# A change to a kernel

A Trainium2 kernel in raw Bass. Each change is traced through the code before it is run; then its result is given, and at the end why.

## The inputs

From the reference program:

~~~python
kernel_name = 'mk_adaln_d1_jaxref_r4_3edea1'
~~~

The reference program's inputs, by name, type and shape:

~~~text
L0_attn_x: float32 [8, 1024, 256]
L0_attn_Wq: float32 [256, 256]
L0_attn_bq: float32 [256]
L0_attn_Wk: float32 [256, 256]
L0_attn_bk: float32 [256]
L0_attn_Wv: float32 [256, 256]
L0_attn_bv: float32 [256]
L0_attn_Wp: float32 [256, 256]
L0_attn_bp: float32 [256]
L0_ffn_wqkv: float32 [2, 256, 1536]
L0_ffn_q_scale: float32 [2, 64]
L0_ffn_k_scale: float32 [2, 64]
L0_ffn_wo: float32 [2, 512, 256]
L0_ffn_ln_g: float32 [2, 256]
L0_ffn_ln_b: float32 [2, 256]
L0_ffn_w1: float32 [2, 256, 1364]
L0_ffn_b1: float32 [2, 1364]
L0_ffn_w2: float32 [2, 682, 256]
L0_ffn_b2: float32 [2, 256]
L0_c: float32 [8, 256]
L0_wmod: float32 [256, 1536]
~~~

## The kernel

This version passes the check below. Parts that the changes do not touch are left out, as marked.

~~~python
from contextlib import ExitStack
import numpy as np
import concourse.bass as bass
from concourse import mybir
F32 = mybir.dt.float32
F32R = mybir.dt.float32r
BF16 = mybir.dt.bfloat16
I32 = mybir.dt.int32
ALU = mybir.AluOpType
ACT = mybir.ActivationFunctionType
AX = mybir.AxisListType
P = 128
B, T, C = 8, 1024, 256
# ... lines 14 to 17 left out
MASKED = -1e30
# ... lines 19 to 78 left out
        self.sem, self.per, self.by, self.seen = sems.enter_context(nc.semaphore(name)), per, by, 0
# ... lines 80 to 86 left out
        self.eng, self.i, self.seen = eng, i, 0
# ... lines 88 to 101 left out
def modulation_stage(nc, sems, c_in, wmod, mod_dram):
    with ExitStack() as ctx:
        sb = lambda name, shape, dt=F32: ctx.enter_context(nc.sbuf_tensor(name, shape, dt))
# ... lines 105 to 118 left out
        ident_made = sems.enter_context(nc.semaphore("m_ident_made"))
# ... lines 120 to 137 left out
        def _(pool):
            pool.memset(ident[:, :], 0.0).then_inc(ident_made, 1)
            pool.wait_ge(ident_made, 1)
            pool.affine_select(out=ident[:, :], in_=ident[:, :], compare_op=ALU.not_equal, fill=1.0,
                               base=0, pattern=[[-1, B]], channel_multiplier=1).then_inc(ident_made, 1)
# ... lines 143 to 185 left out
NSTEP = len(STEPS1)
LAST = G1 - 1
UNIT_AT = ((5, 1), (3, 0), (2, 0), (0, 0), (5, 0), (4, 0), (1, 0), (4, 1), (7, 1), (7, 0), (6, 1), (6, 0))
UNITS = [(t, piece, pair) for t, piece in UNIT_AT for pair in range(2)]
assert sorted(UNIT_AT) == [(t, piece) for t in range(TB) for piece in range(t // 4 + 1)]
NUNIT = len(UNITS)
PER_STEP = NUNIT // NSTEP
UNIT_LEAD = 4
def units_at(g, n):
    k = PER_STEP * (n + UNIT_LEAD)
    group, k = (g + 1, k) if k < NUNIT else (g + 2, k - NUNIT)
    return [(group % G1, k + j, group // G1) for j in range(PER_STEP)]
PREP_AT = {(1, 0): [("xT", 0), ("xT", 1)]}
for _n, (_m, _half) in enumerate((m, half) for m in (0, CK, 1, CK + 1) for half in range(2)):
    PREP_AT[1, 1 + _n] = [("qk", _m, _half)]
for _q, _at in enumerate(((3, 7), (3, 9), (3, 10), (0, 0))):
    PREP_AT[_at] = [("v", _q)]
MATRICES = (0, CK, 1, CK + 1)
AFTER_AT = {(0, 3): [("yT", 0), ("yT", 1)]}
for _q in range(4):
    AFTER_AT[0, 4 + _q] = [("wp", _q)]
def stream_of(what):
    return {"s": "s", "u": "u", "xT": "prep", "qk": "prep", "v": "prep", "yT": "after", "wp": "after"}[what[0]]
def step_fills(g, n, ahead, mode):
    units = [(("u", group, k), ahead + later) for group, k, later in units_at(g, n) if mode != "closing" or later == 0]
    fills = [(("s", g, n, 0), ahead)] + units[:1] + [(("s", g, n, 1), ahead)] + units[1:]
    if mode == "body":
        fills += [(what, ahead if g == 0 else 1) for what in PREP_AT.get((g, n), [])]
        fills += [(what, 0) for what in AFTER_AT.get((g, n), [])]
    return fills
def fill_orders():
    in_order = lambda table: [what for at in sorted(table, key=lambda at: ((at[0] - 1) % G1, at[1])) for what in table[at]]
    later_groups = [(g, n) for g in range(1, G1) for n in range(NSTEP)]
    body = [x for g, n in later_groups for x in step_fills(g, n, 0, "body")]
    body += [x for n in range(NSTEP) for x in step_fills(0, n, 1, "body")]
    lead = [(what, 0) for what in in_order(PREP_AT)] + [(("u", 0, k), 0) for k in range(NUNIT)]
    lead += [(("u", 1, k), 0) for k in range(PER_STEP * UNIT_LEAD)]
    lead += [x for n in range(NSTEP) for x in step_fills(0, n, 0, "lead")]
    closing = [x for g, n in later_groups for x in step_fills(g, n, 0, "closing")]
    closing += [(what, 0) for what in in_order(AFTER_AT)]
    return {"lead": lead, "body": body, "closing": closing}
NSLOT = 3
ORDERS = fill_orders()
SLOT_OF = {what: n % NSLOT for n, (what, _) in enumerate(ORDERS["body"])}
def fill_counts():
    groups_first = lambda what: (what[1], what[2:]) if what[0] in "su" else (0, ())
    seen, counts = {}, {}
    for what, _ in sorted(ORDERS["body"], key=lambda x: groups_first(x[0]) if x[0][0] in "su" else (0, ())):
        key = stream_of(what), SLOT_OF[what]
        counts[what] = seen.get(key, 0)
        seen[key] = counts[what] + 1
    return counts, seen
COUNT_OF, FILLS_OF = fill_counts()
def fills_before():
    before = {}
    for mode, order in ORDERS.items():
        last = {} if mode == "lead" else {SLOT_OF[what]: (what, at - 1) for what, at in ORDERS["body"]}
        for what, at in order:
            before[mode, what] = last.get(SLOT_OF[what])
            last[SLOT_OF[what]] = (what, at)
    return before
FILL_BEFORE = fills_before()
def attention_stage(nc, sems, x_in, w_in, b_in, mod_dram, x1_dram, f_dram, parts_unused, max_unused, turns):
    with ExitStack() as ctx:
        sb = lambda name, shape, dt=F32: ctx.enter_context(nc.sbuf_tensor(name, shape, dt))
        ps = lambda name, shape, dt=F32: ctx.enter_context(nc.psum_tensor(name, shape, dt))
        sig = lambda name, per, by=1: Signal(sems, nc, name, per, by)
        plain = lambda name: sems.enter_context(nc.semaphore(name))
        NW = 4
        NT = len(TERMS_Q)
        parts_dram = [nc.dram_tensor(f"a_parts_{n}", (2, C, T), F32, kind="Internal").ap() for n in "qk"]
        w_hi = sb("a_w_hi", [P, CK, NW, C], F32R)
        w_lo = sb("a_w_lo", [P, CK, NW, C], F32R)
        b_qk = sb("a_b_qk", [P, 2, CK])
        b_v = sb("a_b_v", [P, 1, C])
# ... lines 261 to 269 stand in the diff
        x1 = sb("a_x1", [P, TB, C])
        f_t = sb("a_f_t", [P, TB, C])
        y = sb("a_y", [P, TB, C])
        norms = {}
        for name in ("x", "f"):
            norms[name] = dict(stats=sb(f"a_{name}_stats", [P, TB, 6]), aggr=sb(f"a_{name}_aggr", [P, TB, 2]),
                               rstd=sb(f"a_{name}_rstd", [P, TB]), var=sb(f"a_{name}_var", [P, TB]),
                               log=sb(f"a_{name}_log", [P, TB]), tmp=sb(f"a_{name}_tmp", [P, TB]))
        h_hi = sb("a_h_hi", [P, CK, T], F32R)
        h_lo = sb("a_h_lo", [P, CK, T], F32R)
        qk_p = sb("a_qk_p", [P, 2, 2, T], F32R)
        q_st = sb("a_q_st", [P, H1 // 2, T], F32R)
        k_st = sb("a_k_st", [P, H1 // 2, T], F32R)
        v_t = sb("a_v_t", [P, TB, H1, VW])
        e_t = sb("a_e_t", [P, 2, 4, 512])
        w_raw = e_t[:, :, :, :].rearrange("p a b (c n) -> p (a b c) n", n=C)[:, 0:CK * NW, :]\
            .rearrange("p (k w) n -> p k w n", k=CK)
        mx = sb("a_mx", [P, 2, 2, 2, 2, TB])
        nm = sb("a_nm", [P, 2, 2, TB])
        m_part = sb("a_m_part", [4 * TB, 2, P], F32R)
        o_un = sb("a_o_un", [P, 512])
        o_rec = sb("a_o_rec", [P, 4, 4])
        ring = [ps(f"a_ring{n}", [P, 1024]) for n in range(NSLOT)]
        outp = ps("a_outp", [P, 512])
        misc = ps("a_misc", [P, 512])
        w_loaded = plain("a_w_loaded")
        const_made = plain("a_const_made")
        hi_split = plain("a_w_hi_split")
        lo_split = plain("a_w_lo_split")
        end_scaled = plain("a_end_scaled")
        end_done = plain("a_end_done")
        END = 6
        x_loaded = sig("a_x_loaded", 1, 16)
        mod_in_loaded = sig("a_mod_in_loaded", 1, 16)
        x_var = sig("a_x_var", 1)
        x_seeded = sig("a_x_seeded", 1)
        x_rstd = sig("a_x_rstd", 1)
        x_scaling = sig("a_x_scaling", 1)
        x_scaled = sig("a_x_scaled", 2)
        h_ready = sig("a_h_ready", 1)
        full = {key: sig(f"a_{key[0]}_full{key[1]}", n) for key, n in FILLS_OF.items()}
        read = {key: sig(f"a_{key[0]}_read{key[1]}", n) for key, n in FILLS_OF.items()}
        xT_hi = sig("a_xT_hi", CK)
        qk_hi = sig("a_qk_hi", 4 * CK)
        qk_split = sig("a_qk_split", 4 * CK)
        parts_stored = [sig(f"a_parts_stored{n}", CK, 16) for n in range(2)]
        stacks_free = sig("a_stacks_free", LAST)
        stacks_loaded = [sig(f"a_stacks_loaded{g}", 4 * NT, 16) for g in range(G1)]
        nm_done = sig("a_nm_done", G1)
        max_turned = sig("a_max_turned", G1)
        max_hi = sig("a_max_hi", G1)
        max_taken = sig("a_max_taken", G1)
        NMAX = 4
        max_loaded = [sig(f"a_max_loaded{g}", NMAX, 16) for g in range(G1)]
        mod_loaded = sig("a_mod_loaded", 1, 16)
        xr_loaded = sig("a_xr_loaded", 1, 16)
        values_met = sig("a_values_met", G1 * NSTEP)
        out_read = sig("a_out_read", 2 * G1)
        out_turned = sig("a_out_turned", 2 * G1)
        out_taken = sig("a_out_taken", 2 * G1)
        yT_hi = sig("a_yT_hi", CK)
        gated = sig("a_gated", 4)
        biased = sig("a_biased", 1)
        x1_done = sig("a_x1_done", 2)
        f_var = sig("a_f_var", 1)
        f_seeded = sig("a_f_seeded", 1)
        f_rstd = sig("a_f_rstd", 1)
        f_scaling = sig("a_f_scaling", 1)
        f_scaled = sig("a_f_scaled", 2)
        f_done = sig("a_f_done", 1)
        x1_stored = sig("a_x1_stored", 1, 16)
        f_stored = sig("a_f_stored", 1, 16)
        var_of, seeded_of, rstd_of = ({"x": x, "f": f} for x, f in ((x_var, f_var), (x_seeded, f_seeded),
                                                                    (x_rstd, f_rstd)))
        NORM_STEPS = 4
# ... lines 345 to 394 left out
                    for j, part in enumerate(terms):
                        rows = parts_dram[w][part, 4 * g * D1:(4 * g + 4) * D1, :]\
                            .rearrange("(p r d) t -> r d p t", r=2, d=D1)
                        for r in range(2):
                            to = st[64 * r + j * D1:64 * r + (j + 1) * D1, 2 * g:2 * g + 2, :]
                            sp.dma_start(to.bitcast(F32), rows[r]).then_inc(stacks_loaded[g].sem, 16)
            def scores_are_met(g, i):
                sp.wait_ge(values_met.sem, values_met.at(i, g * NSTEP))
                sp.sem_inc(stacks_free.sem, 1)
            def pass_maxima(g, a):
                sp.wait_ge(max_taken.sem, max_taken.at(a, g + 1))
                for r in range(2):
                    for j in range(2):
                        sp.dma_start(q_st[64 * r + KROWS + j:64 * r + KROWS + j + 1, 2 * g:2 * g + 2, :]
                                     .rearrange("j p (b t) -> j (p b) t", t=P).bitcast(F32),
                                     m_part[2 * TB * r:2 * TB * (r + 1), j, :].bitcast(F32))\
                          .then_inc(max_loaded[g].sem, 16)
            def load_rows(a):
                sp.wait_ge(f_stored.sem, f_stored.at(a, 0))
                sp.dma_start(modb[:, :, :].rearrange("p r c -> p (r c)"), mod_rows(a, 2, NMOD - 1))\
                  .then_inc(mod_loaded.sem, 16)
                sp.wait_ge(x1_stored.sem, x1_stored.at(a, 0))
                sp.dma_start(x1[:, :, :], rows_of(x_in, a)).then_inc(xr_loaded.sem, 16)
            def store_x1(a):
                sp.wait_ge(x1_done.sem, x1_done.at(a, 2))
                sp.dma_start(rows_of(x1_dram, a), x1[:, :, :]).then_inc(x1_stored.sem, 16)
            def begin_next(a):
                load_x(a + 2, (a + 2) % turns)
                store_parts(0, a + 1)
                store_parts(1, a + 1)
                load_stacks(0, a + 1)
            def later_groups(a, last=False):
                scores_are_met(2, a)
                load_stacks(1, a + 1)
                store_parts(2, a + 1)
                store_parts(3, a + 1)
                pass_maxima(3, a)
                scores_are_met(3, a)
                load_stacks(2, a + 1)
                pass_maxima(0, a + 1)
                scores_are_met(4, a)
                load_stacks(3, a + 1)
                pass_maxima(1, a + 1)
                store_x1(a)
                if not last:
                    begin_next(a + 1)
                pass_maxima(2, a + 1)
                sp.wait_ge(f_done.sem, f_done.at(a, 1))
                sp.dma_start(rows_of(f_dram, a), f_t[:, :, :]).then_inc(f_stored.sem, 16)
                load_rows(a + 1)
            store_parts(0, 0)
            store_parts(1, 0)
            load_stacks(0, 0)
            load_x(1, 1)
            store_parts(2, 0)
            store_parts(3, 0)
            for g in range(1, G1):
                load_stacks(g, 0)
            pass_maxima(0, 0)
            load_rows(0)
            pass_maxima(1, 0)
            begin_next(0)
            pass_maxima(2, 0)
            for i in range(turns - 2):
                later_groups(i)
            later_groups(turns - 2, last=True)
            pass_maxima(3, turns - 1)
            store_x1(turns - 1)
            sp.wait_ge(end_done, 2)
            sp.dma_start(rows_of(f_dram, turns - 1), f_t[:, :, :]).then_inc(f_stored.sem, 16)
            sp.wait_ge(f_stored.sem, f_stored.at(turns, 0))
            sp.wait_ge(x1_stored.sem, x1_stored.at(turns, 0))
            sp.wait_ge(x_loaded.sem, x_loaded.at(turns, 1))
            sp.wait_ge(mod_in_loaded.sem, mod_in_loaded.at(turns, 1))
# ... lines 469 to 493 stand in the diff
            def modulate(dst, src, name, shift, scale, scaling, scaled, done, a):
                aggr, rstd = norms[name]["aggr"], norms[name]["rstd"]
                pool.wait_ge(rstd_of[name].sem, rstd_of[name].at(a, 1))
                pool.sem_inc(scaling.sem, 1)
                for t in range(TB):
                    ins = pool.tensor_scalar(dst[:, t, :], src[:, t, :], aggr[:, t, 0:1], rstd[:, t:t + 1],
                                             ALU.subtract, ALU.mult)
                ins.then_inc(scaled.sem, 1)
                pool.wait_ge(scaled.sem, scaled.at(a, 1))
                pool.tensor_tensor(dst[:, :, :], dst[:, :, :], scale.broadcast_to([P, TB, C]), ALU.mult)\
                    .then_inc(scaled.sem, 1)
                pool.wait_ge(scaled.sem, scaled.at(a, 2))
                pool.tensor_tensor(dst[:, :, :], dst[:, :, :], shift.broadcast_to([P, TB, C]), ALU.add)\
                    .then_inc(done.sem, 1)
            def modulate_x(a):
                pool.wait_ge(mod_in_loaded.sem, mod_in_loaded.at(a, 1))
                modulate(xl, xl, "x", mod_in[:, 0:1, :], mod_in[:, 1:2, :], x_scaling, x_scaled, h_ready, a)
            pool.sem_inc(x_scaled.sem, 2)
            pool.sem_inc(x_scaling.sem, 1)
            modulate_x(1)
            def body(i, closing=False):
                pool_steps.start(pool, i)
                pool.wait_ge(mod_loaded.sem, mod_loaded.at(i, 1))
                pool.wait_ge(xr_loaded.sem, xr_loaded.at(i, 1))
                pool_steps.step(pool.tensor_tensor(gate_bp[:, 0, :], modb[:, 0, :], b_p[:, :], ALU.mult))
                pool.tensor_tensor(x1[:, :, :], x1[:, :, :], gate_bp[:, :, :].broadcast_to([P, TB, C]),
                                   ALU.add).then_inc(biased.sem, 1)
                if not closing:
                    modulate_x(i + 2)
                pool.wait_ge(biased.sem, biased.at(i, 1))
                for p in range(1 if closing else 2):
                    pool.wait_ge(gated.sem, gated.at(i, 2 * p + 2))
                    half = slice(4 * p, 4 * p + 4)
                    pool.tensor_tensor(x1[:, half, :], x1[:, half, :], f_t[:, half, :], ALU.add)\
                        .then_inc(x1_done.sem, 1)
                if closing:
                    rows, shape = f_t[:, END:TB, :], [P, TB - END, C]
                    pool.wait_ge(end_scaled, 1)
                    pool.tensor_tensor(rows, rows, modb[:, 2:3, :].broadcast_to(shape), ALU.mult)\
                        .then_inc(end_scaled, 1)
                    pool.wait_ge(end_scaled, 2)
                    pool.tensor_tensor(rows, rows, modb[:, 1:2, :].broadcast_to(shape), ALU.add).then_inc(end_done, 1)
                else:
                    modulate(f_t, x1, "f", modb[:, 1:2, :], modb[:, 2:3, :], f_scaling, f_scaled, f_done, i)
                pool_steps.end()
            for i in range(turns - 1):
                body(i)
            body(turns - 1, closing=True)
        def inverse_root(act, chain, name, a):
            n = norms[name]
            act.wait_ge(var_of[name].sem, var_of[name].at(a, 1))
            chain.step(act.activation(n["log"][:, :], n["var"][:, :], ACT.Ln))
            act.activation(n["rstd"][:, :], n["log"][:, :], ACT.Exp, scale=-0.5).then_inc(seeded_of[name].sem, 1)
        @block.scalar
        def _(act):
            act.preload_act_table_set("natural_log_exp_and_others")
            act.wait_ge(w_loaded, 16 * (NW + 4))
            act.mul(w_raw[:, :, 0, :], w_raw[:, :, 0, :], D1 ** -0.5).then_inc(hi_split, 1)
            act.mul(b_qk[:, 0, :], b_qk[:, 0, :], D1 ** -0.5).then_inc(hi_split, 1)
            act.wait_ge(hi_split, 2)
            act.activation(w_hi[:, :, :, :], w_raw, ACT.Copy).then_inc(hi_split, 1)
            def program(mode, i):
                chain = act_lead_steps if mode == "lead" else act_steps
                chain.start(act, 0 if mode == "lead" else i)
                def high(what, done, a):
                    slot, filled, _, k = slot_of(what)
                    act.wait_ge(filled.sem, filled.at(a, k + 1))
                    act.activation(h_hi[:, what[1], :], slot[:, :], ACT.Copy).then_inc(done.sem, 1)
                def qk_high(what, a):
                    _, m, half = what
                    j = MATRICES.index(m)
                    slot, filled, _, k = slot_of(what)
                    act.wait_ge(filled.sem, filled.at(a, k + 1))
                    if half == 0:
                        stored = parts_stored[j % 2]
                        act.wait_ge(stored.sem, stored.at(a, j // 2))
                        if j == 0:
                            act.wait_ge(stacks_loaded[LAST].sem, stacks_loaded[LAST].at(a, 0))
                    act.activation(qk_p[:, j % 2, 0, 512 * half:512 * half + 512], slot[:, 0:512], ACT.Identity,
                                   bias=b_qk[:, m // CK, m % CK:m % CK + 1]).then_inc(qk_hi.sem, 1)
                def exponentials(g, n, pair, a):
                    half, s = STEPS1[n]
                    step = g * NSTEP + n
                    slot, filled, back, k = slot_of(("s", g, n, pair))
                    act.wait_ge(filled.sem, filled.at(a, k + 1))
                    if pair == 0:
                        act.wait_ge(values_met.sem, values_met.at(a, step - 1))
                    cols = 512 * (half + 1) - max(512 * half, P * s)
                    act.activation(e_t[:, step % 2, 2 * pair:2 * pair + 2, 0:cols],
                                   slot[:, :].rearrange("p (h t) -> p h t", h=2)[:, :, 0:cols],
                                   ACT.Exp).then_inc(back.sem, 1)
                def copy_output(g, half, a):
                    act.wait_ge(values_met.sem, values_met.at(a, g * NSTEP + (NSTEP if half else 4)))
                    act.wait_ge(out_turned.sem, out_turned.at(a, 2 * g + half))
                    act.activation(o_un[:, :], outp[:, :], ACT.Copy).then_inc(out_read.sem, 1)
                def maxima_high(g, a):
                    act.wait_ge(max_turned.sem, max_turned.at(a, g + 1))
                    for other in range(G1):
                        loaded = max_loaded[other]
                        act.wait_ge(loaded.sem, loaded.at(a, NMAX if other < g else 0))
                    act.activation(m_part[:, 0, :], misc[0:4 * TB, 0:P], ACT.Copy).then_inc(max_hi.sem, 1)
                if mode == "lead":
                    inverse_root(act, chain, "x", 0)
                    for c in range(CK):
                        high(("xT", c), xT_hi, 0)
                    for m in MATRICES:
                        for half in range(2):
                            qk_high(("qk", m, half), 0)
                    inverse_root(act, chain, "x", 1)
                    maxima_high(0, 0)
                    act.wait_ge(lo_split, 1)
                for g, a in groups(mode, i):
                    nxt, nxt_a = (g + 1) % G1, a + (g + 1) // G1
                    for n in range(NSTEP):
                        for pair in range(2):
                            exponentials(g, n, pair, a)
                        if n == 0 and mode != "lead":
                            copy_output((g - 1) % G1, 1, a - (g == 0))
                        if n == 4:
                            copy_output(g, 0, a)
                        if mode == "body":
                            for what in PREP_AT.get((g, n), []):
                                if what[0] == "xT":
                                    high(what, xT_hi, i + 1)
                                elif what[0] == "qk":
                                    qk_high(what, i + 1)
                            for what in AFTER_AT.get((g, n), []):
                                if what[0] == "yT":
                                    high(what, yT_hi, i)
                            if (g, n) == (2, 9):
                                inverse_root(act, chain, "x", i + 2)
                            if (g, n) == (0, 11):
                                inverse_root(act, chain, "f", i)
                        if n == 8 and has_maxima(mode, g):
                            maxima_high(nxt, nxt_a)
                if mode == "closing":
                    copy_output(LAST, 1, i)
                    for c in range(CK):
                        high(("yT", c), yT_hi, i)
                    inverse_root(act, chain, "f", i)
# ... lines 634 to 640 stand in the diff
                    slot, filled, _, _ = slot_of(what)
                    before = FILL_BEFORE[mode, what]
                    if before is not None:
                        other, at = before
                        read_of(other, i + at)
                    return slot, filled
                def read_of(what, a):
                    _, _, back, k = slot_of(what)
                    pe.wait_ge(back.sem, back.at(a, k + 1))
                def turn_chunk(what, src, a):
                    slot, filled = fill(what, a)
                    c = what[1]
                    for t in range(TB):
                        mm = pe.transpose(slot[:, t * P:(t + 1) * P], src[:, t, c * P:(c + 1) * P], ident[:, :])
                    mm.then_inc(filled.sem, 1)
                def three(out, lhs, rhs, first, last):
                    for j, (a, b) in enumerate(((0, 0), (0, 1), (1, 0))):
                        mm = pe.matmul(out, lhs[a], rhs[b], start=(first and j == 0), stop=(last and j == 2))
                    return mm
                def project_tokens(what, w, a):
                    slot, filled = fill(what, a)
                    for t in range(2):
                        tok = slice((2 * what[1] + t) * P, (2 * what[1] + t + 1) * P)
                        for c in range(CK):
                            mm = three(slot[:, t * C:(t + 1) * C], (h_hi[:, c, tok], h_lo[:, c, tok]),
                                       (w_hi[:, c, w, :], w_lo[:, c, w, :]), c == 0, c == CK - 1)
                    mm.then_inc(filled.sem, 1)
                def project_qk(what, a):
                    _, m, half = what
                    if (m, half) == (0, 0):
                        for c in range(CK):
                            read_of(("xT", c), a)
                    slot, filled = fill(what, a)
                    w, col = m // CK, slice((m % CK) * P, (m % CK + 1) * P)
                    tok = slice(512 * half, 512 * half + 512)
                    for c in range(CK):
                        mm = three(slot[:, 0:512], (w_hi[:, c, w, col], w_lo[:, c, w, col]),
                                   (h_hi[:, c, tok], h_lo[:, c, tok]), c == 0, c == CK - 1)
                    mm.then_inc(filled.sem, 1)
                def prepare(what, a):
                    if what[0] == "xT":
                        if what[1] == 0:
                            pe.wait_ge(h_ready.sem, h_ready.at(a, 1))
                        turn_chunk(what, xl, a)
                    elif what[0] == "qk":
                        project_qk(what, a)
                    else:
                        project_tokens(what, 2, a)
                def finish(what, a):
                    if what[0] == "yT":
                        if what[1] == 0:
                            pe.wait_ge(out_taken.sem, out_taken.at(a, 2 * G1))
                        turn_chunk(what, y, a)
                    else:
                        if what[1] == 0:
                            for c in range(CK):
                                read_of(("yT", c), a)
                        project_tokens(what, 3, a)
                def add_mask(slot, at, mask, spans):
                    for part, (lo, hi) in enumerate(spans):
                        for r in range(2):
                            rows = slice(64 * r, 64 * r + 64)
                            mm = pe.matmul(slot[:, 512 * r + at + lo:512 * r + at + hi], ident_h[rows, part, :],
                                           mask[rows, part, lo:hi], start=False, stop=(part == 1))
                    return mm
                def first_pass(g, k, a):
                    t, piece, pair = UNITS[k]
                    if k == 0:
                        pe.wait_ge(stacks_loaded[g].sem, stacks_loaded[g].at(a, 4 * NT))
                    slot, filled = fill(("u", g, k), a)
                    cols = min(512, (t + 1) * P - 512 * piece)
                    diagonal = piece == t // 4
                    for r in range(2):
                        rows = slice(64 * r, 64 * r + KROWS)
# ... lines 715 to 717 left out
                    if diagonal:
                        mm = add_mask(slot, cols - P, mask_ts, ((0, P), (64, P)))
# ... lines 720 to 727 left out
                def scores(g, n, pair, a):
# ... lines 729 to 732 left out
                    slot, filled = fill(("s", g, n, pair), a)
# ... lines 734 to 737 left out
                    if diagonal:
                        mm = add_mask(slot, 0, mask_st, ((0, 64), (0, P)))
# ... lines 740 to 805 left out
        def _(dve):
            def program(mode, i):
# ... lines 808 to 850 left out
                    dve.wait_ge(read[name].sem, read[name].at(a, k + 1))
                    dve.sem_inc(qk_split.sem, 1)
                def take_values(what, a):
                    slot, filled, back, k = slot_of(what)
                    dve.wait_ge(filled.sem, filled.at(a, k + 1))
                    dve.tensor_tensor(v_t[:, 2 * what[1]:2 * what[1] + 2, :, 0:D1],
                                      slot[:, 0:2 * C].rearrange("p (t h d) -> p t h d", t=2, d=D1),
                                      b_v[:, :, :].rearrange("p o (h d) -> p o h d", d=D1)
                                      .broadcast_to([P, 2, H1, D1]), ALU.add).then_inc(back.sem, 1)
                def reduce_unit(g, k, a):
                    t, piece, pair = UNITS[k]
                    slot, filled, back, n = slot_of(("u", g, k))
                    cols = min(512, (t + 1) * P - 512 * piece)
                    dve.wait_ge(filled.sem, filled.at(a, n + 1))
                    dve.reduce_max(mx[:, g % 2, :, pair, piece, t:t + 1],
                                   slot[:, :].rearrange("p (r c) -> p r c", r=2)[:, :, 0:cols], AX.X)\
                       .then_inc(back.sem, 1)
                def maxima(g, a):
                    for n in range(NSLOT):
                        back = read["u", n]
                        so_far = sum(SLOT_OF["u", h, k] == n for h in range(g + 1) for k in range(NUNIT))
                        dve.wait_ge(back.sem, back.at(a, so_far))
                    dve.tensor_tensor(nm[:, :, :, :], mx[:, g % 2, :, :, 0, :], mx[:, g % 2, :, :, 1, :], ALU.max)\
                       .then_inc(nm_done.sem, 1)
                def maxima_low(g, a):
                    dve.wait_ge(max_hi.sem, max_hi.at(a, g + 1))
                    dve.tensor_tensor(m_part[:, 1, :], misc[0:4 * TB, 0:P], m_part[:, 0, :].bitcast(F32), ALU.subtract)\
                       .then_inc(max_taken.sem, 1)
                def divide_output(g, half, a):
                    dve.wait_ge(out_turned.sem, out_turned.at(a, 2 * g + half + 1))
                    o = misc[:, :].rearrange("p (t h d) -> p t h d", t=4, h=4)
                    step(dve.reciprocal(o_rec[:, :, :], o[:, :, :, D1]))
                    dst = y[:, 4 * half:4 * half + 4, 4 * g * D1:(4 * g + 4) * D1]\
                        .rearrange("p t (h d) -> p t h d", h=4)
                    dve.tensor_tensor(dst, o[:, :, :, 0:D1], o_rec[:, :, :].unsqueeze(3).broadcast_to([P, 4, 4, D1]),
                                      ALU.mult).then_inc(out_taken.sem, 1)
                def gate(what, a):
                    slot, filled, back, k = slot_of(what)
                    ts = slice(2 * what[1], 2 * what[1] + 2)
                    dve.wait_ge(filled.sem, filled.at(a, k + 1))
                    if what[1] == 0:
                        dve.wait_ge(f_stored.sem, f_stored.at(a, 0))
                        dve.wait_ge(mod_loaded.sem, mod_loaded.at(a, 1))
                    dve.tensor_tensor(f_t[:, ts, :], slot[:, 0:2 * C].rearrange("p (t c) -> p t c", c=C),
                                      modb[:, 0:1, :].broadcast_to([P, 2, C]), ALU.mult).then_inc(back.sem, 1)
                    name = stream_of(what), SLOT_OF[what]
                    dve.wait_ge(read[name].sem, read[name].at(a, k + 1))
                    dve.sem_inc(gated.sem, 1)
                def x1_statistics(p, a):
                    dve.wait_ge(x1_done.sem, x1_done.at(a, p + 1))
                    return statistics("f", x1, range(4 * p, 4 * p + 4))
                def finish(what, a):
                    if what[0] == "yT":
                        low(what, yT_hi, a)
                    else:
                        gate(what, a)
                def x_statistics(a):
                    dve.wait_ge(x_loaded.sem, x_loaded.at(a, 1))
                    step(statistics("x", xl, range(TB)))
                    variances("x")
                if mode == "lead":
                    x_statistics(0)
                    dve.wait_ge(hi_split, 3)
                    dve.tensor_tensor(w_lo[:, :, :, :], w_raw, w_hi[:, :, :, :].bitcast(F32), ALU.subtract)\
                        .then_inc(lo_split, 1)
                    nearer("x", 0)
                    dve.wait_ge(rstd_of["x"].sem, rstd_of["x"].at(0, 1))
                    step(normalise(xl, xl, "x", range(TB)))
                    dve.wait_ge(mod_in_loaded.sem, mod_in_loaded.at(0, 1))
                    step(dve.tensor_tensor(xl[:, :, :], xl[:, :, :], mod_in[:, 1:2, :].broadcast_to([P, TB, C]),
                                           ALU.mult))
                    dve.tensor_tensor(xl[:, :, :], xl[:, :, :], mod_in[:, 0:1, :].broadcast_to([P, TB, C]),
                                      ALU.add).then_inc(h_ready.sem, 1)
                    for c in range(CK):
                        low(("xT", c), xT_hi, 0)
# ... lines 926 to 932 stand in the diff
                        reduce_unit(0, k, 0)
                        if k == NUNIT // 2:
                            x_statistics(1)
                        if k == NUNIT * 3 // 4:
                            nearer("x", 1)
                    maxima(0, 0)
                    maxima_low(0, 0)
                    for k in range(PER_STEP * UNIT_LEAD):
                        reduce_unit(1, k, 0)
                for g, a in groups(mode, i):
                    nxt, nxt_a = (g + 1) % G1, a + (g + 1) // G1
                    for n in range(NSTEP):
                        units = [(group, k, a + later) for group, k, later in units_at(g, n)
                                 if mode != "closing" or later == 0]
                        for group, k, at in units[:1]:
                            reduce_unit(group, k, at)
                        if n == 2 and mode != "lead":
                            divide_output((g - 1) % G1, 1, a - (g == 0))
                        if n == 6:
                            divide_output(g, 0, a)
                        if n == 9 and has_maxima(mode, g):
                            maxima_low(nxt, nxt_a)
                        for group, k, at in units[1:]:
                            reduce_unit(group, k, at)
                        if n == NSTEP - 1 - UNIT_LEAD and has_maxima(mode, g):
                            maxima(nxt, nxt_a)
                        if mode == "body":
                            for what in PREP_AT.get((g, n), []):
                                if what[0] == "xT":
                                    low(what, xT_hi, i + 1)
                                elif what[0] == "qk":
                                    qk_low(what, i + 1)
                                else:
                                    take_values(what, i + 1)
                            for what in AFTER_AT.get((g, n), []):
                                finish(what, i)
                            if g == 2 and n < TB:
                                if n == 0:
                                    dve.wait_ge(x_loaded.sem, x_loaded.at(i + 2, 1))
                                ins = statistics("x", xl, [n])
                                if n == TB - 1:
                                    step(ins)
                            if (g, n) == (2, 8):
                                variances("x")
                            if (g, n) == (2, 11):
                                nearer("x", i + 2)
                            if (g, n) == (0, 9):
                                x1_statistics(0, i)
                            if (g, n) == (0, 10):
                                step(x1_statistics(1, i))
                                variances("f")
                            if (g, n) == (0, 11):
                                nearer("f", i)
                if mode == "closing":
                    divide_output(LAST, 1, i)
                    for at in sorted(AFTER_AT):
                        for what in AFTER_AT[at]:
                            finish(what, i)
                    dve.wait_ge(gated.sem, gated.at(i, 4))
                    dve.wait_ge(biased.sem, biased.at(i, 1))
                    dve.tensor_tensor(x1[:, 4:TB, :], x1[:, 4:TB, :], f_t[:, 4:TB, :], ALU.add)\
                        .then_inc(x1_done.sem, 1)
                    dve.wait_ge(x1_done.sem, x1_done.at(i, 2))
                    step(statistics("f", x1, range(TB)))
                    variances("f")
                    nearer("f", i)
                    dve.wait_ge(rstd_of["f"].sem, rstd_of["f"].at(i, 1))
                    normalise(f_t, x1, "f", range(END, TB)).then_inc(end_scaled, 1)
                    step(normalise(f_t, x1, "f", range(END)))
                    step(dve.tensor_tensor(f_t[:, 0:END, :], f_t[:, 0:END, :],
                                           modb[:, 2:3, :].broadcast_to([P, END, C]), ALU.mult))
                    dve.tensor_tensor(f_t[:, 0:END, :], f_t[:, 0:END, :], modb[:, 1:2, :].broadcast_to([P, END, C]),
                                      ALU.add).then_inc(end_done, 1)
                if mode == "body":
# ... lines 1007 to 1039 left out
def rotary_tables():
# ... lines 1041 to 1043 left out
    base = (half + f(0.4 * D2)) / f(1.4 * D2)
    scale = base[None, :] ** ((np.arange(T, dtype=f) - f(T // 2)) / f(WIN // 2))[:, None]
    two = lambda a, b: np.concatenate([a, b], axis=1).astype(f)
    cos, sin, scale = two(np.cos(freqs), np.cos(freqs)), two(-np.sin(freqs), np.sin(freqs)), two(scale, scale)
    up = f(-QK_SCALE) * scale
    rows = np.stack([cos * up, sin * up, cos / scale, sin / scale]).astype(f)
# ... lines 1050 to 1116 left out
def layers_stage(nc, sems, pre, f_in, f_out, tables, weights, mod_dram, x1_dram, turns):
    with ExitStack() as ctx:
        sb = lambda name, shape, dt=F32: ctx.enter_context(nc.sbuf_tensor(f"{pre}_{name}", shape, dt))
        ps = lambda name, shape, dt=F32: ctx.enter_context(nc.psum_tensor(f"{pre}_{name}", shape, dt))
        plain = lambda name: sems.enter_context(nc.semaphore(f"{pre}_{name}"))
# ... lines 1122 to 1180 left out
        const_made = plain("const_made")
# ... lines 1182 to 1251 left out
        for n, at in ((0, 4), (1, 6)):
# ... lines 1253 to 1272 left out
        def _(sp):
# ... lines 1274 to 1324 left out
            sp.wait_ge(const_made, n_const)
# ... lines 1326 to 1368 left out
        def _(pool):
            pool.memset(ident[:, :], 0.0).then_inc(const_made, 1)
            pool.memset(mask[:, :, :], 0.0).then_inc(const_made, 1)
            for t in turned:
                pool.memset(t[:, :, 0:1].bitcast(F32), 0.0).then_inc(const_made, 1)
            pool.memset(hs[:, :, :], 0.0).then_inc(const_made, 1)
            pool.wait_ge(const_made, 5)
            pool.affine_select(out=ident[:, :], in_=ident[:, :], compare_op=ALU.not_equal, fill=1.0, base=0,
                               pattern=[[-1, P]], channel_multiplier=1).then_inc(const_made, 1)
            m = mask[:, :, :].rearrange("p a (b n) -> p (a b) n", b=2)
            pool.affine_select(out=m[:, 0:4:3, :], in_=m[:, 0:4:3, :], compare_op=ALU.is_ge, fill=-MASKED,
                               base=0, pattern=[[0, 2], [1, WIN]], channel_multiplier=-1).then_inc(const_made, 1)
            pool.affine_select(out=m[:, 1:3, :], in_=m[:, 1:3, :], compare_op=ALU.is_ge,
                               fill=-MASKED, base=0, pattern=[[0, 2], [-1, WIN]], channel_multiplier=1)\
                .then_inc(const_made, 1)
            for x in range(2):
                for n in range(CK):
                    pool.memset(w1_p[x][:, n, :, HID:HPAD].bitcast(F32), 0.0).then_inc(const_made, 1)
                pool.memset(w2_p[x][:, HK - 1, :].bitcast(F32), 0.0).then_inc(const_made, 1)
            pool.memset(b1_c[:, :, :], 0.0).then_inc(const_made, 1)
# ... lines 1389 to 1464 left out
        def _(act):
# ... lines 1466 to 1468 left out
            act.wait_ge(const_made, n_const)
# ... lines 1470 to 1610 left out
        def _(pe):
            pe.wait_ge(const_made, n_const)
            def fill(what):
# ... lines 1614 to 1620 left out
            def turn_rows(g, i, half):
# ... lines 1622 to 1624 left out
                for c in range(CK):
                    slot, done = fill(("fT", i, half, c))
# ... lines 1627 to 1630 left out
            def project(what, w):
# ... lines 1632 to 1635 left out
                slot, done = fill((what, w))
# ... lines 1637 to 1642 left out
            def turn_qk(what, w):
# ... lines 1644 to 1648 left out
                slot, done = fill((what, w))
# ... lines 1650 to 1695 left out
            def project_out(w):
                pe.wait_ge(ot_read, w + 1)
                slot, done = fill(("wo", w))
# ... lines 1699 to 1702 left out
            def turn_unit(u):
                pe.wait_ge(normed, u + 1)
                slot, done = fill(("hT", u))
# ... lines 1706 to 1710 left out
            def first_products(u, m):
# ... lines 1712 to 1714 left out
                slot, done = fill(("ag", u, m))
# ... lines 1716 to 1720 left out
            def second_products(u):
                slot, done = fill(("w2", u))
# ... lines 1723 to 1778 left out
        def _(dve):
# ... lines 1780 to 1783 left out
            dve.wait_ge(const_made, n_const)
# ... lines 1785 to 2017 left out
~~~

## The check

Each version is built for the chip and then run in the instruction-level simulator with its race detector on. The run must end, and the outputs must be finite and agree with the reference within bounds. A version can fail by a data race, a semaphore race, a deadlock, NaN or inf, wrong values, a read of memory that it has not written, or a refusal by the build. The simulator fills memory that was never written with NaN and refuses most reads of bytes that still belong to an earlier tile. The race detector takes semaphore waits and drains, with what follows from them, as order. Queue order serves between TensorE's matmuls and transposes, except in the row-tile case below; on another engine it does not order a compute instruction's write after an earlier compute instruction's read, whatever the distance. It also counts as data races, when nothing orders them, two engines on one PSUM bank and 32-partition quadrant, reads included; two matmuls from different row tiles of one tiling mode into one bank and quadrant; and two Pool instructions in which different Q7 cores both read or both write the same 16 partitions, the cores being counted from each operand's start partition. A wait on an engine's compute instruction covers its earlier compute instructions. Most reads of SBUF or PSUM bytes last written under another tensor's name are refused, padding included.

## Change 1, to the kernel above

~~~diff
--- before.py
+++ after.py
@@ -261,9 +261,10 @@
         b_p = sb("a_b_p", [P, C])
         gate_bp = sb("a_gate_bp", [P, 1, C])
         ident = sb("a_ident", [P, P])
-        ident_h = sb("a_ident_h", [P, 2, P], BF16)
-        mask_ts = sb("a_mask_ts", [P, 2, P], BF16)
-        mask_st = sb("a_mask_st", [P, 2, P], BF16)
+        blank = sb("a_blank", [P, 2, P])
+        ident_h = sb("a_ident_h", [P, 2, P], F32R)
+        mask_ts = sb("a_mask_ts", [P, 2, P], F32R)
+        mask_st = sb("a_mask_st", [P, 2, P], F32R)
         mod_in = sb("a_mod_in", [P, 2, C])
         modb = sb("a_modb", [P, NMOD - 3, C])
         xl = sb("a_xl", [P, TB, C])
@@ -469,25 +470,23 @@
         @block.gpsimd
         def _(pool):
             pool.memset(ident[:, :], 0.0).then_inc(const_made, 1)
-            pool.memset(ident_h[:, :, :], 0.0).then_inc(const_made, 1)
-            pool.memset(mask_ts[:, :, :], 0.0).then_inc(const_made, 1)
-            pool.memset(mask_st[:, :, :], 0.0).then_inc(const_made, 1)
+            pool.memset(blank[:, :, :], 0.0).then_inc(const_made, 1)
             pool.memset(v_t[:, :, :, D1:VW], 0.0).then_inc(const_made, 1)
-            pool.wait_ge(const_made, 5)
+            pool.wait_ge(const_made, 3)
             pool.memset(v_t[:, :, :, D1:D1 + 1], 1.0).then_inc(const_made, 1)
             pool.memset(mx[:, :, :, :, :, :], MASKED).then_inc(const_made, 1)
             for r in range(2):
-                pool.wait_ge(const_made, 7 + r)
+                pool.wait_ge(const_made, 5 + r)
                 pool.memset(k_st[64 * r + 32:64 * r + 64, :, :].bitcast(F32), -1.0).then_inc(const_made, 1)
-            pool.wait_ge(const_made, 9)
+            pool.wait_ge(const_made, 7)
             pool.affine_select(out=ident[:, :], in_=ident[:, :], compare_op=ALU.not_equal, fill=1.0, base=0,
                                pattern=[[-1, P]], channel_multiplier=1).then_inc(const_made, 1)
             for r in range(2):
                 rows = slice(64 * r, 64 * r + 64)
                 for m, op, fill, sign in ((ident_h, ALU.not_equal, 1.0, 1), (mask_ts, ALU.is_ge, MASKED, 1),
                                           (mask_st, ALU.is_ge, MASKED, -1)):
-                    pool.wait_ge(const_made, 10 + 3 * r + (0 if m is ident_h else 1 if m is mask_ts else 2))
-                    pool.affine_select(out=m[rows, :, :], in_=m[rows, :, :], compare_op=op, fill=fill, base=0,
+                    pool.wait_ge(const_made, 8 + 3 * r + (0 if m is ident_h else 1 if m is mask_ts else 2))
+                    pool.affine_select(out=m[rows, :, :], in_=blank[rows, :, :], compare_op=op, fill=fill, base=0,
                                        pattern=[[64 * sign, 2], [-sign, P]], channel_multiplier=sign)\
                         .then_inc(const_made, 1)
             pool.wait_ge(w_loaded, 16 * (NW + 4))
@@ -634,7 +633,7 @@
             run(act, program)
         @block.tensor
         def _(pe):
-            pe.wait_ge(const_made, 16)
+            pe.wait_ge(const_made, 14)
             pe.wait_ge(lo_split, 1)
             def program(mode, i):
                 def fill(what, a):
@@ -926,7 +925,7 @@
                     for m in MATRICES:
                         for half in range(2):
                             qk_low(("qk", m, half), 0)
-                    dve.wait_ge(const_made, 16)
+                    dve.wait_ge(const_made, 14)
                     for q in range(4):
                         take_values(("v", q), 0)
                     for k in range(NUNIT):
~~~

### Trace

1. The diff, hunk by hunk.
   - Tensors: `blank` is new, [128, 2, 128] fp32. `ident_h`, `mask_ts` and `mask_st` go from BF16 to F32R with their shapes kept.
   - Pool setup: three memsets (`ident_h`, `mask_ts`, `mask_st`) become one of `blank`. The waits move from 5, 7+r, 9, 10+3r+j to 3, 5+r, 7, 8+3r+j. The six half `affine_select`s read `blank[rows]` instead of their own output.
   - TensorE's first wait on `const_made` goes from 16 to 14.
   - VectorE's wait before `take_values` in the lead goes from 16 to 14.

2. Space. Each mask grows from 2·128·2 = 512 B to 1024 B per partition, and `blank` adds 1024 B, so growth is 2560 B. A rough sum of the printed tensors, with 16 heads of 16, `VW` 32 from the `misc` view, and three rows in `modb`:
   - weights 16 KiB; `xl`, `x1`, `f_t`, `y` 32 KiB; `h_hi` and `h_lo` 16 KiB; `qk_p` 16 KiB;
   - `q_st` and `k_st` 64 KiB; `v_t` 16 KiB; `e_t` 16 KiB;
   - small tensors, about 17 KiB with the new ones.

   That is about 193 KiB. The Trainium skill's SBUF page puts the usable part at about 208 KiB per partition. The margin is about 15 KiB, so no close byte count is needed. PSUM is untouched.

3. Do the increments still meet every wait? By hand, after the change:
   - `ident`, `blank` and `v_t[..., D1:VW]` bring `const_made` to 3, and `wait_ge(const_made, 3)` matches.
   - The ones column of `v_t` gives 4 and `mx` gives 5.
   - r = 0 waits for 5, and its `k_st` memset gives 6. r = 1 waits for 6 and gives 7.
   - `wait_ge(const_made, 7)`, then the `ident` select gives 8.
   - r = 0: waits 8, 9, 10, giving 9, 10, 11. r = 1: waits 11, 12, 13, giving 12, 13, 14.

   The total is 14, the value that TensorE and VectorE now wait for. The old run gave 5, 7, 9, 10 and 16, so every constant falls by exactly the two removed memsets. No printed wait asks for more than 14.

4. Could an unprinted wait still ask for 16? Lines 345 to 394 and 740 to 805 are left out, and nothing printed shows one. SP's loads into `k_st` need the -1.0 memsets finished. They follow the stored parts, which come from `qk` projections that TensorE starts only after `pe.wait_ge(const_made, 14)`. So that order exists without a separate wait.

5. Pool overlaps between Q7 cores. The first five memsets start at partition 0 and cover all 128, so each core keeps to its own 16 partitions. The second `v_t` memset overwrites part of the first; `wait_ge(const_made, 3)` stands between them. The `k_st` memsets start at partitions 32 and 96, which shifts the core assignment. Does anything overlap them? The wait for 5 means that all five earlier memsets have completed, the wait for 6 parts the two halves, and the wait for 7 parts the second from the `ident` select.

6. The six half selects work at partitions 0 to 63 and then 64 to 127. Each waits for the count that its predecessor raises: the first at 64 waits for 11, which the last at 0 produces. No two are in flight together. The read of `blank` follows its memset through the wait for 3, and the later waits cover it too. After the last select comes `pool.wait_ge(w_loaded, ...)`, as before. That select still reads and writes partitions 64 to 127, so its footprint against the next Pool instruction does not change.

7. Are the F32R tensors fully written now that their memsets are gone? `m[rows, :, :]` for r = 0 and 1 covers all 128 partitions and the whole [2, 128] free shape. A select writes every element, either the input's zero or the fill. `blank` itself is memset over its full shape. So no byte of `ident_h` or of a mask stays NaN, and each is written under its own name.

8. Do the contents agree? `pattern`, `base`, `channel_multiplier`, `compare_op` and `fill` are unchanged, and the input was zero before as well. In-place and out-of-place selects give the same result. `blank` is never written again by a printed line, so all six reads find zeros.

9. Operand rules. `affine_select` now has an fp32 input and an F32R output on Pool; both are four bytes wide and in SBUF. The Trainium skill does not say whether this instruction takes an F32R output. Elsewhere the kernel writes F32R through `activation` (`w_hi`) and `tensor_tensor` (`w_lo`, from fp32 inputs), while its memsets of F32R go through `.bitcast(F32)`. The new code memsets only fp32 `blank` and lets a computing instruction produce the F32R. This point is not proven, but it follows the F32R producers seen in the kernel.

10. The matmuls in `add_mask`. `pe.matmul(..., ident_h[rows, part, :], mask[rows, part, lo:hi], ...)` now has both operands F32R, so no mixed pair arises. The moving widths are 64 and 128, both even, and the output is fp32 PSUM. F32R operands starting at partitions 0 and 64 match the `rows = slice(64 * r, 64 * r + KROWS)` slices of `first_pass`. Could a different dtype disturb the accumulation? `start=False` adds to the group already open in that bank, and outputs span all 128 partitions, so the quadrants stay the same. The score matmuls themselves stand in lines left out.

11. Row tiles. r = 0 writes columns from 0 (one bank) and r = 1 from 512 (the next bank), because each slot is [128, 1024] fp32. The two row tiles never share a bank within a fill, and the dtype does not alter that.

12. Values. The fill -1e30 is finite in fp32 and in bf16, and it is multiplied by 1.0 or 0.0. The product added to a score stays near -1e30. The maximum ignores it and the `Exp` gives 0. For `mask_ts` the spans (0, 128) and (64, 128), and for `mask_st` (0, 64) and (0, 128), index inside [2, 128] as before. Precision does not worsen.

13. VectorE's changed wait precedes `take_values`, which writes `v_t[..., 0:D1]`. The Pool memsets cover columns from D1 up, and they are complete at 4. The first `reduce_unit` writes `mx` after the `mx` memset, which is complete at 5. The wait for 14 closes both.

14. Weighing. Counts, ordering, coverage and space all close in the printed lines. The riskiest new access is the Pool select reading fp32 `blank` and writing F32R masks for TensorE. Its order closes at `pe.wait_ge(const_made, 14)`, and its remaining doubt is a build refusal over the F32R output. A hidden stale wait for 16 is a smaller doubt. The forecast is a pass.

Verdict before the run: it passes the check (chance of passing: 82 in 100).

### Result

The version passed the check. It also gave the right result on a Trainium2 chip.

## Why change 1 passed

A near version failed with a data race:

~~~text
RaceCondition: Serialization hazard (Pool instruction with Q7 core 4 reading SBUF partitions 64-79 then Pool instruction with Q7 core 0 reading SBUF partitions 64-79): the earlier instruction is Pool instruction #15 and engine Pool is only synchronized with Pool instructions through #14 when the current instruction issues; two Q7 cores both reading, or both writing, the same 16 SBUF partitions at the same time can corrupt data and hang the Pool engine (seen on trn2 hardware). Make the Pool engine wait for the earlier instruction's completion before it issues the current one.
Earlier instruction:
[cut]
~~~

From that version to this one:

~~~diff
--- before.py
+++ after.py
@@ -486,4 +486,5 @@
                 for m, op, fill, sign in ((ident_h, ALU.not_equal, 1.0, 1), (mask_ts, ALU.is_ge, MASKED, 1),
                                           (mask_st, ALU.is_ge, MASKED, -1)):
+                    pool.wait_ge(const_made, 8 + 3 * r + (0 if m is ident_h else 1 if m is mask_ts else 2))
                     pool.affine_select(out=m[rows, :, :], in_=blank[rows, :, :], compare_op=op, fill=fill, base=0,
                                        pattern=[[64 * sign, 2], [-sign, P]], channel_multiplier=sign)\
~~~

The easiest place to break was Pool's setup. The `ident` select starts at partition 0 and spans 128, so core 4 serves partitions 64-79. The r = 1 selects read `blank[rows, :, :]` from partition 64, so core 0 serves those same partitions. The tensors differ, but by the message's rule two Q7 cores reading the same 16 partitions at once is a hazard.

The line that keeps it right is `pool.wait_ge(const_made, 8 + 3 * r + ...)`. At its first trip it asks for 8, the value that the `ident` select's own increment produces after the wait for 7. The select has therefore finished before any half select issues.

The near version lacks that line. Its last Pool wait before the selects is then `pool.wait_ge(const_made, 7)`, which fits "only synchronized with Pool instructions through #14". The message's pair, core 4 then core 0 reading 64-79, is likely the `ident` select (#15) and the first r = 1 select. No other printed Pool instruction between that wait and the r = 1 selects reads those partitions from start 0. The r = 0 selects stay on partitions 0-63.

The rest holds by count: two fewer memsets lower the total from 16 to 14, and the TensorE and VectorE waits follow. The two halves write every element of the F32R masks.

The trace in hindsight. The forecast was right. Step 6 decided it: "Each waits for the count that its predecessor raises". With step 3's value 8 from the `ident` select, this closes the hazard that the near version shows, though the trace never named the core 4 against core 0 pair and put the greatest risk on the F32R output instead. The counts 3, 5, 7, 8 to 14 and the growth of 2560 B recount correctly.

The result settles the open doubts: the build takes an `affine_select` from fp32 into F32R (step 9), and no left-out line asks `const_made` for more than 14 (step 4). Step 10 rested partly on the left-out score matmuls. In step 6 the order of the last select before the next full-width Pool instruction was left at an unchanged footprint.

To carry over. When Pool instructions that start at different partitions follow one another, map each operand's partitions to Q7 cores from its own start, even when the tensors differ, and check that a wait on the earlier instruction's completion stands between them.
